# First version of a two-layer residual tanh RNN in raw Bass: per-engine loops, counted semaphore edges, and recurrent matmuls on a three-way bf16 split

A Trainium2 kernel in raw Bass, reviewed for correctness before it was run.

## The reference

~~~python
import numpy as np
import jax
import jax.numpy as jnp
def _softmax(x, axis=-1):
    return jax.nn.softmax(x, axis=axis)
def _gelu(x):
    return jax.nn.gelu(x, approximate=True)
def _silu(x):
    return jax.nn.silu(x)
def _sigmoid(x):
    return jax.nn.sigmoid(x)
def _layernorm(x, axis=-1, eps=1e-05):
    m = jnp.mean(x, axis=axis, keepdims=True)
    v = jnp.var(x, axis=axis, keepdims=True)
    return (x - m) / jnp.sqrt(v + eps)
def _scatter_add(tgt, idx, src, axis=0):
    return tgt.at[idx].add(src)
def _segment_sum(src, seg, n):
    return jax.ops.segment_sum(src, seg, n)
kernel_name = 'mk_cond_resid_d2_seqx_r2_10ffca'
def setup_inputs(seed: int=0):
    np.random.seed(seed)
    _w = jnp.asarray
    def _rec_inputs():
        import jax
        import jax.numpy as jnp
        _rk = jax.random.key(seed)
        x = -7.109e-05 + 0.9999 * jax.random.normal(jax.random.fold_in(_rk, 1), (8, 1024, 512), jnp.float32)
        _lenS = 1024 - jax.random.randint(jax.random.fold_in(_rk, 7), (8,), 0, max(1, 1024 // 4) + 1, jnp.int32)
        _lenS2 = 1024 - jax.random.randint(jax.random.fold_in(_rk, 8), (8,), 0, max(1, 1024 // 4) + 1, jnp.int32)
        cond_1024 = -0.00356592 + 0.997978 * jax.random.normal(jax.random.fold_in(_rk, 11), (8, 512), jnp.float32)
        return (x, cond_1024)
    x, cond_1024 = _rec_inputs()
    def _L0_cond_setup():
        import jax, jax.numpy as jnp
        import numpy as np
        import math
        N, T, D, H = (128, 256, 512, 512)
        key = jax.random.key(seed)
        k1, k2, k3, k4 = jax.random.split(key, 4)
        x = jax.random.normal(k1, (N, T, D), dtype=jnp.float32)
        h0 = jax.random.normal(k2, (N, H), dtype=jnp.float32)
        Wx = jax.random.normal(k3, (D, H), dtype=jnp.float32) / math.sqrt(D)
        Wh = jax.random.normal(k4, (H, H), dtype=jnp.float32) / math.sqrt(H)
        b = jnp.zeros((H,), dtype=jnp.float32)
        return {'x': x, 'h0': h0, 'Wx': Wx, 'Wh': Wh, 'b': b}
    _L0_cond_all = _L0_cond_setup()
    _L0_cond_in = {k: v for k, v in _L0_cond_all.items() if k in ('Wx', 'Wh', 'b')}
    del _L0_cond_all
    def _L1_cond_setup():
        import jax, jax.numpy as jnp
        import numpy as np
        N, T, D, H = (128, 256, 512, 512)
        key = jax.random.key(seed)
        k1, k2, k3, k4 = jax.random.split(key, 4)
        x = jax.random.normal(k1, (N, T, D), dtype=jnp.float32)
        h0 = jax.random.normal(k2, (N, H), dtype=jnp.float32)
        Wx = jax.random.normal(k3, (D, H), dtype=jnp.float32) / np.sqrt(D)
        Wh = jax.random.normal(k4, (H, H), dtype=jnp.float32) / np.sqrt(H)
        b = jnp.zeros((H,), dtype=jnp.float32)
        return {'x': x, 'h0': h0, 'Wx': Wx, 'Wh': Wh, 'b': b}
    _L1_cond_all = _L1_cond_setup()
    _L1_cond_in = {k: v for k, v in _L1_cond_all.items() if k in ('Wx', 'Wh', 'b')}
    del _L1_cond_all
    return {'x': x, 'cond_1024': cond_1024, 'L0_cond_Wx': _L0_cond_in['Wx'], 'L0_cond_Wh': _L0_cond_in['Wh'], 'L0_cond_b': _L0_cond_in['b'], 'L1_cond_Wx': _L1_cond_in['Wx'], 'L1_cond_Wh': _L1_cond_in['Wh'], 'L1_cond_b': _L1_cond_in['b']}
def reference(x, cond_1024, L0_cond_Wx, L0_cond_Wh, L0_cond_b, L1_cond_Wx, L1_cond_Wh, L1_cond_b):
    import jax
    import jax.numpy as jnp
    def _L0_cond_ref(x, h0, Wx, Wh, b):
        import jax, jax.numpy as jnp
        import numpy as np
        import math
        N, T, D, H = (128, 256, 512, 512)
        xW = jnp.einsum('ntd,dh->nth', x, Wx) + b
        def step(h_prev, xw_t):
            h_next = jnp.tanh(h_prev @ Wh + xw_t)
            return (h_next, h_next)
        _, hs = jax.lax.scan(step, h0, jnp.swapaxes(xW, 0, 1))
        return jnp.swapaxes(hs, 0, 1)
    def _L1_cond_ref(x, h0, Wx, Wh, b):
        import jax, jax.numpy as jnp
        import numpy as np
        N, T, D, H = (128, 256, 512, 512)
        xW = jnp.einsum('ntd,dh->tnh', x, Wx) + b
        def step(h, xw_t):
            h_next = jnp.tanh(h @ Wh + xw_t)
            return (h_next, h_next)
        _, hs = jax.lax.scan(step, h0, xW)
        return jnp.swapaxes(hs, 0, 1)
    x = x + _L0_cond_ref(x, cond_1024, L0_cond_Wx, L0_cond_Wh, L0_cond_b)
    x = x + _L1_cond_ref(x, cond_1024, L1_cond_Wx, L1_cond_Wh, L1_cond_b)
    return x
_drawn_inputs = setup_inputs
def setup_inputs(seed=0):
    import zlib
    import numpy as np
    out = dict(_drawn_inputs(seed))
    spreads = {'L0_cond_b': (0.0, 0.1), 'L1_cond_b': (0.0, 0.1)}
    factors = {}
    for name, (base, spread) in spreads.items():
        noise = np.random.default_rng([zlib.crc32(name.encode()), seed]).standard_normal(out[name].shape)
        drawn = base * np.exp(spread * noise) if base else spread * noise
        out[name] = jnp.asarray(drawn.astype(out[name].dtype))
    for name, factor in factors.items():
        out[name] = (out[name] * factor).astype(out[name].dtype)
    return out
~~~

## The kernel

A first version; none has passed the check yet.

The kernel runs both recurrent layers in one pass over 32-step chunks, with layer 1 lagging layer 0 by two chunks so that the tensor engine can alternate between them. Each fp32 hidden state and recurrent weight is split exactly into three bf16 parts, so the recurrence runs at bf16 speed with close to fp32 accuracy. Input projections for coming chunks are spread between the recurrent steps. The tensor, scalar and vector engines unroll the ramp and the tail and loop over the steady middle, and each of them subtracts what it has consumed from its semaphores on every trip.

~~~python
from contextlib import ExitStack
import numpy as np
import concourse.bass as bass
from concourse import mybir
F32 = mybir.dt.float32
BF16 = mybir.dt.bfloat16
ALU = mybir.AluOpType
ACT = mybir.ActivationFunctionType
AX = mybir.AxisListType
P = 128
B, T, D = 8, 1024, 512
KC = D // P
TC = 32
NCH = T // TC
COLS = KC * B
PARTS = 3
RING = 8
GROUP = 4
DMA = 16
LAG = 2
FIRST_DUAL = LAG
END = NCH + LAG
TURN = 2
TURNS = (NCH - FIRST_DUAL) // TURN - 1
AFTER = FIRST_DUAL + TURN * TURNS
PROJ = [[n for n in range(2 * KC * KC) if 1 + n * (TC - 3) // (2 * KC * KC) == s] for s in range(TC)]
class Edge:
    def __init__(self, sem, taken):
        self.sem, self.taken, self.base = sem, taken, 0
    def wait(self, eng, n):
        if n > self.base:
            eng.wait_ge(self.sem, n - self.base)
    def settle(self, eng, slot):
        n = max(self.taken(slot), 0)
        if n > self.base:
            eng.sem_inc(self.sem, self.base - n)
        self.base = n
    def jump(self, slot):
        self.base = self.taken(slot)
def stretches(eng, slot, edges):
    def settle(at):
        for e in edges:
            e.settle(eng, at)
    for i in range(FIRST_DUAL):
        slot(i)
    settle(FIRST_DUAL)
    with eng.Fori(0, TURNS, 1):
        for i in range(FIRST_DUAL, FIRST_DUAL + TURN):
            slot(i)
        settle(FIRST_DUAL + TURN)
    for e in edges:
        e.jump(AFTER)
    for i in range(AFTER, END):
        slot(i)
def build(nc, x, h_init, weights, out):
    ctx = ExitStack()
    with ctx:
        def sb(name, shape, dt=F32):
            return ctx.enter_context(nc.sbuf_tensor(name, shape, dt))
        def sem(name):
            return ctx.enter_context(nc.semaphore(name))
        def upper(ap):
            return ap.bitcast(BF16).rearrange("p (n two) -> p n two", two=2)[:, :, 1]
        LAYERS = (0, 1)
        wx = [sb(f"wx{l}", [P, KC, D]) for l in LAYERS]
        wh = [sb(f"wh{l}", [P, KC * D]) for l in LAYERS]
        wh_rest = [sb(f"wh_rest{l}", [P, KC * D]) for l in LAYERS]
        wh_part = [sb(f"wh_part{l}", [P, PARTS, KC, D], BF16) for l in LAYERS]
        bias = [sb(f"bias{l}", [P, KC]) for l in LAYERS]
        h = [sb(f"h{l}", [P, RING, PARTS, COLS]) for l in LAYERS]
        z_rec = [sb(f"z_rec{l}", [P, COLS]) for l in LAYERS]
        z = [sb(f"z{l}", [P, COLS]) for l in LAYERS]
        x_in = [sb(f"x_in{i}", [P, TC, COLS]) for i in range(2)]
        x_mid = [sb(f"x_mid{i}", [P, TC, COLS]) for i in range(2)]
        x_out = [sb(f"x_out{i}", [P, TC, COLS]) for i in range(2)]
        xw = [[sb(f"xw{l}_{i}", [P, TC, COLS]) for i in range(2)] for l in LAYERS]
        ps_rec = [[ctx.enter_context(nc.psum_tensor(f"ps_rec{l}_{i}", [P, 512], F32))
                   for i in range(2)] for l in LAYERS]
        ps_proj = [ctx.enter_context(nc.psum_tensor(f"ps_proj{m}", [P, 512], F32)) for m in range(KC)]
        s_wx = [sem(f"wx_loaded{l}") for l in LAYERS]
        s_wh = [sem(f"wh_loaded{l}") for l in LAYERS]
        s_split = [sem(f"wh_split{l}") for l in LAYERS]
        s_small = sem("small_loaded")
        def steps(l):
            return lambda s: TC * (s - LAG * l)
        def edges(name, taken):
            return [Edge(sem(f"{name}{l}"), taken(l)) for l in LAYERS]
        rec_done = edges("rec_done", steps)
        z_done = edges("z_done", steps)
        h_done = edges("h_done", steps)
        split_done = edges("split_done", steps)
        summed = edges("summed", steps)
        rest_done = edges("rest_done", steps)
        proj_done = edges("proj_done", lambda l: lambda s: KC * (s + 1 - LAG * l))
        xw_done = edges("xw_done", lambda l: lambda s: KC * (s - LAG * l))
        x_loaded = Edge(sem("x_loaded"), lambda s: DMA * (s + 1))
        mid_done = Edge(sem("mid_done"), lambda s: s - 1)
        mid_seen = Edge(sem("mid_seen"), None)
        out_done = Edge(sem("out_done"), None)
        out_free = Edge(sem("out_free"), lambda s: DMA * (s - LAG))
        stored = out_free.sem
        block = ctx.enter_context(nc.Block())
        def runs(l, i):
            return LAG * l <= i < NCH + LAG * l
        def projected(l, i):
            c = i + 1 - LAG * l
            return c if 0 <= c < NCH else None
        @block.sync
        def _(sp):
            sp.dma_start(x_in[0][:, :, :], x[:, 0:TC, :]).then_inc(x_loaded.sem, DMA)
            sp.dma_start(wx[0][:, :, :], weights[0][0].rearrange("(k p) n -> p k n", p=P)).then_inc(s_wx[0], DMA)
            sp.dma_start(bias[0][:, :], weights[0][2]).then_inc(s_small, DMA)
            sp.dma_start(bias[1][:, :], weights[1][2]).then_inc(s_small, DMA)
            for l in LAYERS:
                sp.dma_start(h[l][:, RING - 1, 0, :], h_init).then_inc(s_small, DMA)
            sp.dma_start(x_in[1][:, :, :], x[:, TC:2 * TC, :]).then_inc(x_loaded.sem, DMA)
            sp.dma_start(wx[1][:, :, :], weights[1][0].rearrange("(k p) n -> p k n", p=P)).then_inc(s_wx[1], DMA)
            for i in range(1, END + 1):
                if i + 1 < NCH:
                    mid_seen.wait(sp, i)
                    sp.dma_start(x_in[(i + 1) % 2][:, :, :],
                                 x[:, (i + 1) * TC:(i + 2) * TC, :]).then_inc(x_loaded.sem, DMA)
                c = i - LAG - 1
                if c >= 0:
                    out_done.wait(sp, c + 1)
                    sp.dma_start(out[:, c * TC:(c + 1) * TC, :], x_out[c % 2][:, :, :]).then_inc(stored, DMA)
            sp.wait_ge(stored, (TURN + NCH) * DMA - out_free.taken(AFTER))
        @block.tensor
        def _(pe):
            def recur(l, i, t):
                n = TC * (i - LAG * l) + t
                split_done[l].wait(pe, n + 1)
                bank = ps_rec[l][n % 2][:, 0:PARTS * COLS].rearrange("p (s m b) -> p s m b", s=PARTS, m=KC)
                parts = h[l][:, (n - 1) % RING, :, :].bitcast(BF16).rearrange(
                    "p s (k b two) -> p s k b two", k=KC, two=2)
                for m in range(KC):
                    for k in range(KC):
                        for s in range(PARTS):
                            first = m == 0 and k == 0 and s == 0
                            last = m == KC - 1 and k == KC - 1 and s == PARTS - 1
                            mm = pe.matmul(bank[:, :, m, :], wh_part[l][:, s, k, m * P:(m + 1) * P],
                                           parts[:, :, k, :, 1], start=first, stop=last,
                                           skip_group_check=True)
                mm.then_inc(rec_done[l].sem, 1)
            def project(l, c, n):
                m, k = n // KC, n % KC
                if n == 0:
                    if l == 0:
                        x_loaded.wait(pe, DMA * (c + 1))
                    else:
                        mid_done.wait(pe, c + 1)
                src = (x_mid if l else x_in)[c % 2][:, :, k * B:(k + 1) * B]
                mm = pe.matmul(ps_proj[m][:, 0:TC * B], wx[l][:, k, m * P:(m + 1) * P], src,
                               start=(k == 0), stop=(k == KC - 1))
                if k == KC - 1:
                    mm.then_inc(proj_done[l].sem, 1)
                elif l == 1 and n == 0:
                    mm.then_inc(mid_seen.sem, 1)
            def slot(i):
                for t in range(TC):
                    if runs(0, i):
                        recur(0, i, t)
                    for n in PROJ[t]:
                        l = 1 - n // (KC * KC)
                        c = projected(l, i)
                        if c is not None:
                            project(l, c, n % (KC * KC))
                    if runs(1, i):
                        recur(1, i, t)
            pe.wait_ge(s_wx[0], DMA)
            for n in range(KC * KC):
                project(0, 0, n)
            for l in LAYERS:
                pe.wait_ge(s_split[l], 1)
                pe.wait_ge(s_wx[1], DMA)
            stretches(pe, slot, [*split_done, x_loaded, mid_done])
        @block.scalar
        def _(act):
            def evacuate(l, c, m):
                proj_done[l].wait(act, KC * c + m + 1)
                act.activation(xw[l][c % 2][:, :, m * B:(m + 1) * B],
                               ps_proj[m][:, 0:TC * B].rearrange("p (t b) -> p t b", b=B),
                               ACT.Identity, bias=bias[l][:, m:m + 1]).then_inc(xw_done[l].sem, 1)
            def tanh(l, i, t):
                n = TC * (i - LAG * l) + t
                z_done[l].wait(act, n + 1)
                act.activation(h[l][:, n % RING, 0, :], z[l][:, :], ACT.Tanh).then_inc(h_done[l].sem, 1)
            def slot(i):
                for t in range(TC):
                    for n in PROJ[t - 1] if t else []:
                        l = 1 - n // (KC * KC)
                        c = projected(l, i)
                        if c is not None and n % KC == KC - 1:
                            evacuate(l, c, n % (KC * KC) // KC)
                    for l in LAYERS:
                        if runs(l, i):
                            tanh(l, i, t)
            for l in LAYERS:
                act.dma_start(wh[l][:, :].rearrange("p (k n) -> p k n", k=KC),
                              weights[l][1].rearrange("(k p) n -> p k n", p=P)).then_inc(s_wh[l], DMA)
            act.wait_ge(s_small, 4 * DMA)
            for m in range(KC):
                evacuate(0, 0, m)
            stretches(act, slot, [*z_done, *proj_done])
        def split_wh(eng, l, step):
            flat = [wh_part[l][:, s, :, :].rearrange("p k n -> p (k n)") for s in range(PARTS)]
            eng.wait_ge(s_wh[l], DMA)
            eng.tensor_copy(flat[0], upper(wh[l][:, :]))
            eng.tensor_tensor(wh_rest[l][:, :], wh[l][:, :], upper(wh[l][:, :]), ALU.subtract).then_inc(step, 1)
            eng.wait_ge(step, 1)
            eng.tensor_copy(flat[1], upper(wh_rest[l][:, :]))
            eng.tensor_tensor(flat[2], wh_rest[l][:, :], upper(wh_rest[l][:, :]), ALU.subtract).then_inc(s_split[l], 1)
        s_own = [sem(f"wh_rest_done{l}") for l in LAYERS]
        @block.gpsimd
        def _(pool):
            split_wh(pool, 1, s_own[1])
        @block.vector
        def _(dve):
            def split_h(l, r, n):
                full, rest, last = (h[l][:, r, s, :] for s in range(PARTS))
                dve.tensor_tensor(rest, full, upper(full), ALU.subtract).then_inc(rest_done[l].sem, 1)
                rest_done[l].wait(dve, n)
                dve.tensor_tensor(last, rest, upper(rest), ALU.subtract).then_inc(split_done[l].sem, 1)
            def step(l, i, t):
                n = TC * (i - LAG * l) + t
                c = i - LAG * l
                if t == 0:
                    xw_done[l].wait(dve, KC * (c + 1))
                rec_done[l].wait(dve, n + 1)
                dve.tensor_reduce(z_rec[l][:, :],
                                  ps_rec[l][n % 2][:, 0:PARTS * COLS].rearrange("p (s c) -> p c s", s=PARTS),
                                  AX.X, ALU.add).then_inc(summed[l].sem, 1)
                summed[l].wait(dve, n + 1)
                dve.tensor_tensor(z[l][:, :], z_rec[l][:, :], xw[l][c % 2][:, t, :],
                                  ALU.add).then_inc(z_done[l].sem, 1)
                h_done[l].wait(dve, n + 1)
                split_h(l, n % RING, n + 2)
            def residuals(i, t):
                g = slice(t + 1 - GROUP, t + 1)
                r = slice(t % RING + 1 - GROUP, t % RING + 1)
                c = i - LAG
                if runs(1, i):
                    if t == GROUP - 1:
                        out_free.wait(dve, DMA * (c + 1))
                    op = dve.tensor_tensor(x_out[c % 2][:, g, :], x_mid[c % 2][:, g, :], h[1][:, r, 0, :], ALU.add)
                    if t == TC - 1:
                        op.then_inc(out_done.sem, 1)
                if runs(0, i):
                    op = dve.tensor_tensor(x_mid[i % 2][:, g, :], x_in[i % 2][:, g, :], h[0][:, r, 0, :], ALU.add)
                    if t == TC - 1:
                        op.then_inc(mid_done.sem, 1)
            def slot(i):
                for t in range(TC):
                    for l in LAYERS:
                        if runs(l, i):
                            step(l, i, t)
                    if t % GROUP == GROUP - 1:
                        residuals(i, t)
            dve.sem_inc(out_free.sem, TURN * DMA)
            split_wh(dve, 0, s_own[0])
            dve.wait_ge(s_small, 4 * DMA)
            for l in LAYERS:
                split_h(l, RING - 1, 1)
            stretches(dve, slot, [*rec_done, *h_done, *summed, *rest_done, *xw_done, out_free])
def kernel(x, cond_1024, L0_cond_Wx, L0_cond_Wh, L0_cond_b, L1_cond_Wx, L1_cond_Wh, L1_cond_b):
    import concourse.bacc as bacc
    from concourse.bass_utils import run_bass_kernel_spmd
    def by_feature(a):
        return np.ascontiguousarray(a)
    x, cond = np.asarray(x), np.asarray(cond_1024)
    arrays = {
        "x_t": by_feature(x.reshape(B, T, KC, P).transpose(3, 1, 2, 0).reshape(P, T, COLS)),
        "cond_t": by_feature(cond.reshape(B, KC, P).transpose(2, 1, 0).reshape(P, COLS)),
    }
    for l, (wx, wh, b) in enumerate(((L0_cond_Wx, L0_cond_Wh, L0_cond_b), (L1_cond_Wx, L1_cond_Wh, L1_cond_b))):
        arrays[f"wx{l}_in"] = np.ascontiguousarray(wx)
        arrays[f"wh{l}_in"] = np.ascontiguousarray(wh)
        arrays[f"b{l}_in"] = by_feature(np.asarray(b).reshape(KC, P).T)
    nc = bacc.Bacc("TRN2", target_bir_lowering=False, num_devices=1)
    ap = {n: nc.dram_tensor(n, a.shape, mybir.dt.from_np(a.dtype), kind="ExternalInput").ap()
          for n, a in arrays.items()}
    out = nc.dram_tensor("out_t", (P, T, COLS), F32, kind="ExternalOutput").ap()
    build(nc, ap["x_t"], ap["cond_t"], [(ap[f"wx{l}_in"], ap[f"wh{l}_in"], ap[f"b{l}_in"]) for l in (0, 1)], out)
    r = run_bass_kernel_spmd(nc, [arrays], core_ids=[0])
    got = np.asarray(r.results[0]["out_t"])
    return np.ascontiguousarray(got.reshape(P, T, KC, B).transpose(3, 1, 2, 0).reshape(B, T, D))
~~~

## The check

The check is the build for the chip, then a run in the instruction-level simulator with its race detector on. The run must end, and the outputs must be finite and agree with the reference within bounds. The ways it can end:

A. it passes
B. a data race: two accesses to the same memory (SBUF, PSUM or DRAM) that nothing orders, a PSUM bank conflict among them
C. a semaphore race: a wait that different increments can meet, or an increment or clear that is not ordered with a wait and can change what the wait sees
D. deadlock or hang: instructions wait on each other for ever, whether the build finds the cycle, the simulator stops, or the run times out
E. NaN or inf turns up in an output or on the way
F. wrong values: finite, but they differ from the reference by more than the check allows
G. a read of memory that was never written or still holds another tile's data, or an access out of bounds
H. the build refuses the kernel: no space, an operand or instruction that the hardware rules do not allow, or a check of the builder such as low-precision accumulation
I. the chip stops the program with an error

## The review, before the run

**Loop arithmetic.** `TURNS` is 14 and `AFTER` is 30, so the slots are 0–1, then 14 trips of the pair 2–3, then 30–33. `TURN` = 2 keeps the `c % 2` parity. Two chunks are 64 steps, so `n % RING` and `n % 2` repeat. Both layers run in every looped slot (2 to 29), and the largest projected chunk there is 30.

**Settling.** Every `taken` is linear and non-negative from slot 2 on, so 14 subtractions land on `taken(30)`, as `jump` assumes.
- `x_loaded`: 48 is removed before the loop and 32 per trip; slot 30 waits 512−496 = 16.
- `mid_done`: slot 1 waits 1 and `taken(2)` is 1.
- `split_done` and `rest_done` carry one extra count from the initial `split_h`, and the waits n+1 and n+2 match it.
- `out_free`: 32 + 32·16 − 28·16 = 96, which is the final SP wait. DVE's subtractions precede the `out_done` count that SP has already waited for.

Each settled edge is subtracted only by its own waiter.

**PSUM.** Four `ps_rec` and four `ps_proj` tensors fill the eight banks. In `recur` only the first of 48 matmuls has `start`. It clears the bank's bits, and the other column groups overwrite first and then accumulate, which is the idiom the Trainium skill's PSUM page allows. `ps_proj[m]` has no direct free-wait. Its reuse comes about 14 steps after the previous fill, and ACT evacuates one step after a fill, before `tanh`. So `h_done`, `split_done` and the next `recur` order it.

**SBUF reuse.**
- `xw`: chunk c−2 is fully read before the ACT `z_done` wait that precedes the new evacuation.
- Ring of 8: the residual reads of a group of 4 precede the `z_done` that lets `tanh` n+8 overwrite it.
- `x_in`: it is reloaded only after `mid_seen`, which follows `mid_done`.
- `x_mid`: DVE reads it for `x_out` and overwrites the same group in the next instruction. This is an in-order read-then-write on one engine with no wait, probably accepted.
- Same-engine read-after-write is covered by `summed`, `rest_done` and `s_own`.

**Deadlock.** `project(1, i-1)` needs `mid_done` from the end of slot i−1. SP then loads chunk i+1, which PE needs later in slot i, around t = 15. No cycle was found.

**Numerics and layout.** Truncation to 8+8+8 bits is exact, all nine products are summed, and the `(k b)` column order is consistent throughout. SBUF use is about 118 KiB per partition. `project` gives matmul a flat 256-column output and a 32×8 moving operand. The counts agree, but the builder might object.

**Least trusted: DMA streams that share one semaphore.** At start SP issues `x_in[0]` and later `x_in[1]`, both with `.then_inc(x_loaded.sem, DMA)`, and nothing waits in between. PE's first wait, `x_loaded.wait(pe, DMA * (c + 1))` with c = 0, asks for 16 while up to 32 can arrive. On its own, that wait could be met by the other load's increment, or by a mixture of the two. But PE's `s_wx[0]` wait stands before it, for a load that SP issues after `x_in[0]` on the same queue, and likely covers `x_in[0]`. Later loads are safe, because load i+1 is issued only after PE has waited for all earlier ones.

`out_free` has the same shape, without such a wait before it. Stores c and c+1 are issued a slot apart, with no wait for store c's completion. In slot 4 DVE waits for 16 after the subtraction, meaning store 0, but store 1 may already be in flight on the same semaphore and could supply that count. DVE would then overwrite `x_out[0]`.

The Trainium skill's DMA page says completion is not FIFO per issuing engine and asks for one semaphore per in-flight slot. Weights have separate semaphores (`s_wx[l]`, `s_wh[l]`) and `s_small` is awaited in full, so only these two streams are in question. If the checker treats one queue's DMAs as ordered, both are harmless and the version probably passes.

Chances: A 32%, B 10%, C 41%, D 4%, E 1%, F 3%, G 1%, H 7%, I 1%.

Forecast: C

## The result

The version failed with a data race.

~~~text
RaceCondition: Single-core race (core 0)
WRITE(x_mid0) without proper synchronization with prior op READ(x_mid0) which is DVE instruction #313, but this WRITE is only synchronized with DVE instructions through #311.
Prior Instruction I-20740 : DVE TensorTensor wait:S[out_free]>=16 out=[dt.float32@x_out0_set:[[1024, 128], [1, 128]]] in=[dt.float32@x_mid0_set:[[1024, 128], [1, 128]], dt.float32@h1_set:[[768, 128], [96, 4], [1, 32]]] op=AluOpType.add 
Current Instruction I-20741 : DVE TensorTensor out=[dt.float32@x_mid0_set:[[1024, 128], [1, 128]]] in=[dt.float32@x_in0_set:[[1024, 128], [1, 128]], dt.float32@h0_set:[[768, 128], [96, 4], [1, 32]]] op=AluOpType.add 
~~~

## The repair

A later version passed the same check. Against the failing version:

~~~diff
--- before.py
+++ after.py
@@ -23,7 +23,7 @@
 TURN = 2
 TURNS = (NCH - FIRST_DUAL) // TURN - 1
 AFTER = FIRST_DUAL + TURN * TURNS
-PROJ = [[n for n in range(2 * KC * KC) if 1 + n * (TC - 3) // (2 * KC * KC) == s] for s in range(TC)]
+PROJ = [[n for n in range(2 * KC * KC) if 2 + n * (TC - 4) // (2 * KC * KC) == s] for s in range(TC)]
 class Edge:
     def __init__(self, sem, taken):
         self.sem, self.taken, self.base = sem, taken, 0
@@ -93,12 +93,11 @@
         rest_done = edges("rest_done", steps)
         proj_done = edges("proj_done", lambda l: lambda s: KC * (s + 1 - LAG * l))
         xw_done = edges("xw_done", lambda l: lambda s: KC * (s - LAG * l))
-        x_loaded = Edge(sem("x_loaded"), lambda s: DMA * (s + 1))
+        x_loaded = [Edge(sem(f"x_loaded{j}"), lambda s, j=j: DMA * (s // 2 + 1 - j)) for j in range(2)]
         mid_done = Edge(sem("mid_done"), lambda s: s - 1)
         mid_seen = Edge(sem("mid_seen"), None)
         out_done = Edge(sem("out_done"), None)
-        out_free = Edge(sem("out_free"), lambda s: DMA * (s - LAG))
-        stored = out_free.sem
+        out_free = [Edge(sem(f"out_free{j}"), lambda s: DMA * (s - LAG) // 2) for j in range(2)]
         block = ctx.enter_context(nc.Block())
         def runs(l, i):
             return LAG * l <= i < NCH + LAG * l
@@ -107,24 +106,27 @@
             return c if 0 <= c < NCH else None
         @block.sync
         def _(sp):
-            sp.dma_start(x_in[0][:, :, :], x[:, 0:TC, :]).then_inc(x_loaded.sem, DMA)
+            sp.dma_start(x_in[0][:, :, :], x[:, 0:TC, :]).then_inc(x_loaded[0].sem, DMA)
             sp.dma_start(wx[0][:, :, :], weights[0][0].rearrange("(k p) n -> p k n", p=P)).then_inc(s_wx[0], DMA)
             sp.dma_start(bias[0][:, :], weights[0][2]).then_inc(s_small, DMA)
             sp.dma_start(bias[1][:, :], weights[1][2]).then_inc(s_small, DMA)
             for l in LAYERS:
                 sp.dma_start(h[l][:, RING - 1, 0, :], h_init).then_inc(s_small, DMA)
-            sp.dma_start(x_in[1][:, :, :], x[:, TC:2 * TC, :]).then_inc(x_loaded.sem, DMA)
+            sp.dma_start(x_in[1][:, :, :], x[:, TC:2 * TC, :]).then_inc(x_loaded[1].sem, DMA)
             sp.dma_start(wx[1][:, :, :], weights[1][0].rearrange("(k p) n -> p k n", p=P)).then_inc(s_wx[1], DMA)
             for i in range(1, END + 1):
                 if i + 1 < NCH:
                     mid_seen.wait(sp, i)
                     sp.dma_start(x_in[(i + 1) % 2][:, :, :],
-                                 x[:, (i + 1) * TC:(i + 2) * TC, :]).then_inc(x_loaded.sem, DMA)
+                                 x[:, (i + 1) * TC:(i + 2) * TC, :]).then_inc(
+                                     x_loaded[(i + 1) % 2].sem, DMA)
                 c = i - LAG - 1
                 if c >= 0:
                     out_done.wait(sp, c + 1)
-                    sp.dma_start(out[:, c * TC:(c + 1) * TC, :], x_out[c % 2][:, :, :]).then_inc(stored, DMA)
-            sp.wait_ge(stored, (TURN + NCH) * DMA - out_free.taken(AFTER))
+                    sp.dma_start(out[:, c * TC:(c + 1) * TC, :], x_out[c % 2][:, :, :]).then_inc(
+                        out_free[c % 2].sem, DMA)
+            for e in out_free:
+                sp.wait_ge(e.sem, (1 + NCH // 2) * DMA - e.taken(AFTER))
         @block.tensor
         def _(pe):
             def recur(l, i, t):
@@ -146,7 +148,7 @@
                 m, k = n // KC, n % KC
                 if n == 0:
                     if l == 0:
-                        x_loaded.wait(pe, DMA * (c + 1))
+                        x_loaded[c % 2].wait(pe, DMA * (c // 2 + 1))
                     else:
                         mid_done.wait(pe, c + 1)
                 src = (x_mid if l else x_in)[c % 2][:, :, k * B:(k + 1) * B]
@@ -173,7 +175,7 @@
             for l in LAYERS:
                 pe.wait_ge(s_split[l], 1)
                 pe.wait_ge(s_wx[1], DMA)
-            stretches(pe, slot, [*split_done, x_loaded, mid_done])
+            stretches(pe, slot, [*split_done, *x_loaded, mid_done])
         @block.scalar
         def _(act):
             def evacuate(l, c, m):
@@ -235,33 +237,38 @@
                                   ALU.add).then_inc(z_done[l].sem, 1)
                 h_done[l].wait(dve, n + 1)
                 split_h(l, n % RING, n + 2)
-            def residuals(i, t):
-                g = slice(t + 1 - GROUP, t + 1)
-                r = slice(t % RING + 1 - GROUP, t % RING + 1)
-                c = i - LAG
-                if runs(1, i):
-                    if t == GROUP - 1:
-                        out_free.wait(dve, DMA * (c + 1))
-                    op = dve.tensor_tensor(x_out[c % 2][:, g, :], x_mid[c % 2][:, g, :], h[1][:, r, 0, :], ALU.add)
-                    if t == TC - 1:
-                        op.then_inc(out_done.sem, 1)
-                if runs(0, i):
-                    op = dve.tensor_tensor(x_mid[i % 2][:, g, :], x_in[i % 2][:, g, :], h[0][:, r, 0, :], ALU.add)
-                    if t == TC - 1:
-                        op.then_inc(mid_done.sem, 1)
+            def group(t):
+                return slice(t + 1 - GROUP, t + 1), slice(t % RING + 1 - GROUP, t % RING + 1)
+            def sum_out(i, t):
+                c, (g, r) = i - LAG, group(t)
+                if t == GROUP - 1:
+                    out_free[c % 2].wait(dve, DMA * (c // 2 + 1))
+                op = dve.tensor_tensor(x_out[c % 2][:, g, :], x_mid[c % 2][:, g, :], h[1][:, r, 0, :], ALU.add)
+                if t == TC - 1:
+                    op.then_inc(out_done.sem, 1)
+            def sum_mid(i, t):
+                g, r = group(t)
+                op = dve.tensor_tensor(x_mid[i % 2][:, g, :], x_in[i % 2][:, g, :], h[0][:, r, 0, :], ALU.add)
+                if t == TC - 1:
+                    op.then_inc(mid_done.sem, 1)
             def slot(i):
                 for t in range(TC):
                     for l in LAYERS:
                         if runs(l, i):
                             step(l, i, t)
-                    if t % GROUP == GROUP - 1:
-                        residuals(i, t)
-            dve.sem_inc(out_free.sem, TURN * DMA)
+                    if t % GROUP == 0 and t and runs(0, i):
+                        sum_mid(i, t - 1)
+                    if t == 0 and runs(0, i - 1):
+                        sum_mid(i - 1, TC - 1)
+                    if t % GROUP == GROUP - 1 and runs(1, i):
+                        sum_out(i, t)
+            for e in out_free:
+                dve.sem_inc(e.sem, DMA)
             split_wh(dve, 0, s_own[0])
             dve.wait_ge(s_small, 4 * DMA)
             for l in LAYERS:
                 split_h(l, RING - 1, 1)
-            stretches(dve, slot, [*rec_done, *h_done, *summed, *rest_done, *xw_done, out_free])
+            stretches(dve, slot, [*rec_done, *h_done, *summed, *rest_done, *xw_done, *out_free])
 def kernel(x, cond_1024, L0_cond_Wx, L0_cond_Wh, L0_cond_b, L1_cond_Wx, L1_cond_Wh, L1_cond_b):
     import concourse.bacc as bacc
     from concourse.bass_utils import run_bass_kernel_spmd
~~~

## Why

The fault is in `residuals`. In a slot where both layers run, its two adds follow each other on the vector engine. The first, `op = dve.tensor_tensor(x_out[c % 2][:, g, :], x_mid[c % 2][:, g, :], ...)`, reads group `g` of `x_mid`. The second, `op = dve.tensor_tensor(x_mid[i % 2][:, g, :], ...)`, writes a group. Since `c = i - LAG` and `LAG` is 2, `c % 2` equals `i % 2`, so both touch the same bytes. No wait stands between them.

The numbers in the message fit the first such pair. Count only the DVE data instructions:
- `split_wh` gives 4 and the two initial `split_h` calls give 4, so 8.
- Slots 0 and 1 run one layer each: 32 steps of 4 instructions plus 8 residual adds is 136 per slot, so 272.
- Slot 2, t = 0 to 3, runs two layers: 4 · 2 · 4 = 32.

That makes 312, so the add into `x_out` at slot 2, t = 3 is #313. The printed `S[out_free]>=16` agrees, because there c is 0 and the settled base is 0.

Instruction #312 is the `last` subtraction of layer 1, and #311 is the `rest` subtraction before it. The vector engine's newest wait on its own work is `rest_done[l].wait(dve, n)` in that `split_h`, and it proves #311 complete. The `split_done` increment on #312 is waited for only by the tensor engine. The `out_free` wait concerns stores, and here it is met by the initial `sem_inc` of `TURN * DMA`, issued long before the pair. So when the write of `x_mid0` issues, nothing observed covers #313, which is exactly "only synchronized with DVE instructions through #311".

The repair removes this by splitting `residuals` into `sum_out` and `sum_mid` and delaying `sum_mid` by a step. `sum_out(i, t)` stays at the end of a group. `sum_mid(i, t - 1)` comes after the next step, and the last group moves to t = 0 of the next slot. The first data instruction after the read is then the `tensor_reduce` of `step`, and `summed[l].wait(dve, n + 1)` waits for it. As the message tracks DVE completion as a prefix, that wait covers the earlier read too. With the vector engine's queue in order, the read is finished before the write issues. It reuses waits already in the program and adds no semaphore for this pair.

The change to `PROJ` belongs to the same move but orders nothing for this race. `mid_done` now comes after the first step pair of the next slot, so the first projection of layer 1 moves from t = 1 to t = 2. In code order the old place would still not deadlock: the tensor engine issues both t = 0 recurrences before that projection, and `sum_mid` needs nothing that the tensor engine issues after them. The shift therefore looks like slack; the old `PROJ` with the new order was not run.

Splitting `x_loaded` and `out_free` into two edges each, by parity, has nothing to do with the printed message. For `out_free` it answers another hazard, two DMAs in flight on one semaphore, which the review worked out. The failing run stopped on the data race, so it does not settle whether the checker would have rejected the shared `out_free` afterwards. The parts of the repair were not run separately.

A smaller repair for the race alone would put an increment on the `x_out` add and a DVE wait before the `x_mid` add, with that new semaphore settled in the loop like the others (not run). The `x_out` add at `t == TC - 1` already carries the `out_done` increment, so that one would need separate treatment.

## On a chip

The evidence does not show harm on the chip from this read-then-write. The Trainium skill's page "VectorE: DVE Perf Modes" measures stale data for an unwaited read after a write on the same engine and says the pipeline flush is no data fence, but it gives no measurement of a write in one instruction after a read in an earlier one. Here both adds stream the same group in the same order, so the write may well stay behind the read, and that part is inference from the code.

## The review in hindsight

The review found the exact pair and let it go: "DVE reads it for `x_out` and overwrites the same group in the next instruction. This is an in-order read-then-write on one engine with no wait, probably accepted." It assumed that issue order on one engine is enough for a write after a read, and checked nothing to support that.

The code offered a test. The kernel spends `summed`, `rest_done` and `s_own` on same-engine hazards, which the review lists. Asking which wait last proved DVE work complete before the pair leads to `rest_done[l].wait(dve, n)`. That wait ends two instructions before the `x_out` add, so the read is uncovered.

The review rated B at 10% and put its weight on the shared `x_loaded` and `out_free` semaphores. That hazard is well argued for `out_free`, and the repair does separate both, but the run reported the data race first.

## What to carry to other kernels

On one engine, treat a write after a read of the same bytes like any other hazard: find the last wait or explicit drain by which that engine observed its own completed work, and count whether it covers the read. Program order alone did not satisfy the checker here. When a buffer is reused in place by neighbouring instructions, moving the write behind a wait on a later compute instruction of that engine (not on a DMA it issues) can order the pair without a new semaphore. Look for the pairs that have no wait above all where the other same-engine dependencies have been given one.
